# Initialisation of the narrow-block row buffer `rq` ahead of the routed expert loop with conditional row loads

A Trainium2 kernel in Tile, reviewed for correctness before it was run.

## The reference

~~~python
import numpy as np
import jax
import jax.numpy as jnp
def _softmax(x, axis=-1):
    return jax.nn.softmax(x, axis=axis)
def _gelu(x):
    return jax.nn.gelu(x, approximate=True)
def _silu(x):
    return jax.nn.silu(x)
def _sigmoid(x):
    return jax.nn.sigmoid(x)
def _layernorm(x, axis=-1, eps=1e-05):
    m = jnp.mean(x, axis=axis, keepdims=True)
    v = jnp.var(x, axis=axis, keepdims=True)
    return (x - m) / jnp.sqrt(v + eps)
def _scatter_add(tgt, idx, src, axis=0):
    return tgt.at[idx].add(src)
def _segment_sum(src, seg, n):
    return jax.ops.segment_sum(src, seg, n)
kernel_name = 'mk_gnn_ffn_d1_gnn_r16_0338d9'
def setup_inputs(seed: int=0):
    np.random.seed(seed)
    _w = jnp.asarray
    def _rec_inputs():
        import jax
        import jax.numpy as jnp
        _gk = jax.random.key(seed)
        x = -0.000364 + 1 * jax.random.normal(jax.random.fold_in(_gk, 1), (625, 768), jnp.float32)
        src = jax.random.randint(jax.random.fold_in(_gk, 2), (20000,), 0, 625, jnp.int32)
        dst = jax.random.randint(jax.random.fold_in(_gk, 3), (20000,), 0, 625, jnp.int32)
        _o = jnp.argsort(dst, stable=True)
        src = src[_o]
        dst = dst[_o]
        return (x, src, dst)
    x, src, dst = _rec_inputs()
    def _L0_gnn_setup():
        import jax, jax.numpy as jnp
        import numpy as np
        N_NODES = 1250
        N_EDGES = 10000
        IN_DIM = 768
        HID = 256
        HEADS = 4
        OUT_DIM = 768
        LN_EPS = 1e-05
        def _add_self_loops(edge_index, n):
            loop = jnp.arange(n, dtype=edge_index.dtype)
            return jnp.concatenate([edge_index, jnp.stack([loop, loop])], axis=1)
        def gat_conv(x, edge_index, W, a_src, a_dst, bias, heads, out_ch, concat):
            n = x.shape[0]
            ei = _add_self_loops(edge_index, n)
            src, dst = (ei[0], ei[1])
            xl = (x @ W).reshape(n, heads, out_ch)
            alpha_src = jnp.einsum('nhc,hc->nh', xl, a_src)
            alpha_dst = jnp.einsum('nhc,hc->nh', xl, a_dst)
            e = jax.nn.leaky_relu(alpha_src[src] + alpha_dst[dst], 0.2)
            m = jax.ops.segment_max(e, dst, num_segments=n)
            e = jnp.exp(e - m[dst])
            s = jax.ops.segment_sum(e, dst, num_segments=n)
            alpha = e / (s[dst] + 1e-16)
            msg = xl[src] * alpha[:, :, None]
            out = jax.ops.segment_sum(msg, dst, num_segments=n)
            out = out.reshape(n, heads * out_ch) if concat else out.mean(axis=1)
            return out + bias
        def layer_norm(x, g, b):
            mu = jnp.mean(x, axis=-1, keepdims=True)
            var = jnp.var(x, axis=-1, keepdims=True)
            return (x - mu) * jax.lax.rsqrt(var + LN_EPS) * g + b
        key = jax.random.key(seed)
        ks = jax.random.split(key, 16)
        s = 0.02
        HC = HID * HEADS
        return {'x': jax.random.normal(ks[0], (N_NODES, IN_DIM), jnp.float32), 'edge_index': jax.random.randint(ks[1], (2, N_EDGES), 0, N_NODES, jnp.int64 if jax.config.jax_enable_x64 else jnp.int32), 'W1': jax.random.normal(ks[2], (IN_DIM, HC), jnp.float32) * s, 'a_src1': jax.random.normal(ks[3], (HEADS, HID), jnp.float32) * s, 'a_dst1': jax.random.normal(ks[4], (HEADS, HID), jnp.float32) * s, 'b1': jnp.zeros((HC,), jnp.float32), 'g1': jnp.ones((HC,), jnp.float32), 'be1': jnp.zeros((HC,), jnp.float32), 'Wr1': jax.random.normal(ks[5], (IN_DIM, HC), jnp.float32) * s, 'br1': jnp.zeros((HC,), jnp.float32), 'W2': jax.random.normal(ks[6], (HC, OUT_DIM), jnp.float32) * s, 'a_src2': jax.random.normal(ks[7], (1, OUT_DIM), jnp.float32) * s, 'a_dst2': jax.random.normal(ks[8], (1, OUT_DIM), jnp.float32) * s, 'b2': jnp.zeros((OUT_DIM,), jnp.float32), 'g2': jnp.ones((OUT_DIM,), jnp.float32), 'be2': jnp.zeros((OUT_DIM,), jnp.float32), 'Wr2': jax.random.normal(ks[9], (HC, OUT_DIM), jnp.float32) * s, 'br2': jnp.zeros((OUT_DIM,), jnp.float32)}
    _L0_gnn_all = _L0_gnn_setup()
    _L0_gnn_in = {k: v for k, v in _L0_gnn_all.items() if k in ('W1', 'a_src1', 'a_dst1', 'b1', 'g1', 'be1', 'Wr1', 'br1', 'W2', 'a_src2', 'a_dst2', 'b2', 'g2', 'be2', 'Wr2', 'br2')}
    del _L0_gnn_all
    def _L0_ffn_setup():
        import jax, jax.numpy as jnp
        import numpy as np
        B, T, D = (2, 1024, 768)
        H, HS = (12, 64)
        E, K = (8, 1)
        DF = 4 * D
        EPS = 1e-05
        def _ln(x, g, b):
            mu = jnp.mean(x, axis=-1, keepdims=True)
            var = jnp.mean(jnp.square(x - mu), axis=-1, keepdims=True)
            return (x - mu) * jax.lax.rsqrt(var + EPS) * g + b
        key = jax.random.key(seed)
        ks = jax.random.split(key, 12)
        s = 0.02
        return {'x': jax.random.normal(ks[0], (B, T, D), dtype=jnp.float32), 'ln1_g': jnp.ones((D,), jnp.float32), 'ln1_b': jnp.zeros((D,), jnp.float32), 'ln2_g': jnp.ones((D,), jnp.float32), 'ln2_b': jnp.zeros((D,), jnp.float32), 'Wq': jax.random.normal(ks[1], (H, D, HS), jnp.float32) * s, 'Wk': jax.random.normal(ks[2], (H, D, HS), jnp.float32) * s, 'Wv': jax.random.normal(ks[3], (H, D, HS), jnp.float32) * s, 'Wp': jax.random.normal(ks[4], (D, D), jnp.float32) * s, 'bp': jnp.zeros((D,), jnp.float32), 'Wg': jax.random.normal(ks[5], (D, E), jnp.float32) * s, 'W1': jax.random.normal(ks[6], (E, D, DF), jnp.float32) * s, 'b1': jnp.zeros((E, DF), jnp.float32), 'W2': jax.random.normal(ks[7], (E, DF, D), jnp.float32) * s, 'b2': jnp.zeros((E, D), jnp.float32)}
    _L0_ffn_all = _L0_ffn_setup()
    _L0_ffn_in = {k: v for k, v in _L0_ffn_all.items() if k in ('ln1_g', 'ln1_b', 'ln2_g', 'ln2_b', 'Wq', 'Wk', 'Wv', 'Wp', 'bp', 'Wg', 'W1', 'b1', 'W2', 'b2')}
    del _L0_ffn_all
    return {'x': x, 'src': src, 'dst': dst, 'L0_gnn_W1': _L0_gnn_in['W1'], 'L0_gnn_a_src1': _L0_gnn_in['a_src1'], 'L0_gnn_a_dst1': _L0_gnn_in['a_dst1'], 'L0_gnn_b1': _L0_gnn_in['b1'], 'L0_gnn_g1': _L0_gnn_in['g1'], 'L0_gnn_be1': _L0_gnn_in['be1'], 'L0_gnn_Wr1': _L0_gnn_in['Wr1'], 'L0_gnn_br1': _L0_gnn_in['br1'], 'L0_gnn_W2': _L0_gnn_in['W2'], 'L0_gnn_a_src2': _L0_gnn_in['a_src2'], 'L0_gnn_a_dst2': _L0_gnn_in['a_dst2'], 'L0_gnn_b2': _L0_gnn_in['b2'], 'L0_gnn_g2': _L0_gnn_in['g2'], 'L0_gnn_be2': _L0_gnn_in['be2'], 'L0_gnn_Wr2': _L0_gnn_in['Wr2'], 'L0_gnn_br2': _L0_gnn_in['br2'], 'L0_ffn_ln1_g': _L0_ffn_in['ln1_g'], 'L0_ffn_ln1_b': _L0_ffn_in['ln1_b'], 'L0_ffn_ln2_g': _L0_ffn_in['ln2_g'], 'L0_ffn_ln2_b': _L0_ffn_in['ln2_b'], 'L0_ffn_Wq': _L0_ffn_in['Wq'], 'L0_ffn_Wk': _L0_ffn_in['Wk'], 'L0_ffn_Wv': _L0_ffn_in['Wv'], 'L0_ffn_Wp': _L0_ffn_in['Wp'], 'L0_ffn_bp': _L0_ffn_in['bp'], 'L0_ffn_Wg': _L0_ffn_in['Wg'], 'L0_ffn_W1': _L0_ffn_in['W1'], 'L0_ffn_b1': _L0_ffn_in['b1'], 'L0_ffn_W2': _L0_ffn_in['W2'], 'L0_ffn_b2': _L0_ffn_in['b2']}
def reference(x, src, dst, L0_gnn_W1, L0_gnn_a_src1, L0_gnn_a_dst1, L0_gnn_b1, L0_gnn_g1, L0_gnn_be1, L0_gnn_Wr1, L0_gnn_br1, L0_gnn_W2, L0_gnn_a_src2, L0_gnn_a_dst2, L0_gnn_b2, L0_gnn_g2, L0_gnn_be2, L0_gnn_Wr2, L0_gnn_br2, L0_ffn_ln1_g, L0_ffn_ln1_b, L0_ffn_ln2_g, L0_ffn_ln2_b, L0_ffn_Wq, L0_ffn_Wk, L0_ffn_Wv, L0_ffn_Wp, L0_ffn_bp, L0_ffn_Wg, L0_ffn_W1, L0_ffn_b1, L0_ffn_W2, L0_ffn_b2):
    import jax
    import jax.numpy as jnp
    def _L0_gnn_ref(x, edge_index, W1, a_src1, a_dst1, b1, g1, be1, Wr1, br1, W2, a_src2, a_dst2, b2, g2, be2, Wr2, br2):
        import jax, jax.numpy as jnp
        import numpy as np
        N_NODES = 1250
        N_EDGES = 10000
        IN_DIM = 768
        HID = 256
        HEADS = 4
        OUT_DIM = 768
        LN_EPS = 1e-05
        def _add_self_loops(edge_index, n):
            loop = jnp.arange(n, dtype=edge_index.dtype)
            return jnp.concatenate([edge_index, jnp.stack([loop, loop])], axis=1)
        def gat_conv(x, edge_index, W, a_src, a_dst, bias, heads, out_ch, concat):
            n = x.shape[0]
            ei = _add_self_loops(edge_index, n)
            src, dst = (ei[0], ei[1])
            xl = (x @ W).reshape(n, heads, out_ch)
            alpha_src = jnp.einsum('nhc,hc->nh', xl, a_src)
            alpha_dst = jnp.einsum('nhc,hc->nh', xl, a_dst)
            e = jax.nn.leaky_relu(alpha_src[src] + alpha_dst[dst], 0.2)
            m = jax.ops.segment_max(e, dst, num_segments=n)
            e = jnp.exp(e - m[dst])
            s = jax.ops.segment_sum(e, dst, num_segments=n)
            alpha = e / (s[dst] + 1e-16)
            msg = xl[src] * alpha[:, :, None]
            out = jax.ops.segment_sum(msg, dst, num_segments=n)
            out = out.reshape(n, heads * out_ch) if concat else out.mean(axis=1)
            return out + bias
        def layer_norm(x, g, b):
            mu = jnp.mean(x, axis=-1, keepdims=True)
            var = jnp.var(x, axis=-1, keepdims=True)
            return (x - mu) * jax.lax.rsqrt(var + LN_EPS) * g + b
        h0 = x
        h = gat_conv(x, edge_index, W1, a_src1, a_dst1, b1, HEADS, HID, True)
        h = layer_norm(h, g1, be1)
        h = jax.nn.relu(h)
        h = h + (h0 @ Wr1 + br1)
        h1 = h
        h = gat_conv(h, edge_index, W2, a_src2, a_dst2, b2, 1, OUT_DIM, False)
        h = layer_norm(h, g2, be2)
        h = h + (h1 @ Wr2 + br2)
        return h
    def _L0_ffn_ref(x, ln1_g, ln1_b, ln2_g, ln2_b, Wq, Wk, Wv, Wp, bp, Wg, W1, b1, W2, b2):
        import jax, jax.numpy as jnp
        import numpy as np
        B, T, D = (2, 1024, 768)
        H, HS = (12, 64)
        E, K = (8, 1)
        DF = 4 * D
        EPS = 1e-05
        def _ln(x, g, b):
            mu = jnp.mean(x, axis=-1, keepdims=True)
            var = jnp.mean(jnp.square(x - mu), axis=-1, keepdims=True)
            return (x - mu) * jax.lax.rsqrt(var + EPS) * g + b
        b, t, d = x.shape
        h = _ln(x, ln1_g, ln1_b)
        q = jnp.einsum('btd,hds->bhts', h, Wq)
        k = jnp.einsum('btd,hds->bhts', h, Wk)
        v = jnp.einsum('btd,hds->bhts', h, Wv)
        scores = jnp.einsum('bhts,bhus->bhtu', q, k) * d ** (-0.5)
        causal = jnp.tril(jnp.ones((t, t), dtype=bool))
        scores = jnp.where(causal, scores, -jnp.inf)
        att = jax.nn.softmax(scores, axis=-1)
        out = jnp.einsum('bhtu,bhus->bhts', att, v)
        out = out.transpose(0, 2, 1, 3).reshape(b, t, d)
        x = x + out @ Wp + bp
        h2 = _ln(x, ln2_g, ln2_b).reshape(-1, d)
        gate_logits = h2 @ Wg
        w, sel = jax.lax.top_k(gate_logits, K)
        w = jax.nn.softmax(w.astype(jnp.float32), axis=-1).astype(x.dtype)
        n = h2.shape[0]
        combine = jnp.zeros((n, Wg.shape[1]), x.dtype).at[jnp.arange(n)[:, None], sel].add(w)
        hid = jax.nn.relu(jnp.einsum('nd,edf->enf', h2, W1) + b1[:, None, :])
        y = jnp.einsum('enf,efd->end', hid, W2) + b2[:, None, :]
        moe = jnp.einsum('ne,end->nd', combine, y)
        return x + moe.reshape(b, t, d)
    edge_index = jnp.stack([src, dst])
    x = x + _L0_gnn_ref(_layernorm(x, axis=-1), edge_index, L0_gnn_W1, L0_gnn_a_src1, L0_gnn_a_dst1, L0_gnn_b1, L0_gnn_g1, L0_gnn_be1, L0_gnn_Wr1, L0_gnn_br1, L0_gnn_W2, L0_gnn_a_src2, L0_gnn_a_dst2, L0_gnn_b2, L0_gnn_g2, L0_gnn_be2, L0_gnn_Wr2, L0_gnn_br2)
    x = x + _L0_ffn_ref(_layernorm(x, axis=-1)[None], L0_ffn_ln1_g, L0_ffn_ln1_b, L0_ffn_ln2_g, L0_ffn_ln2_b, L0_ffn_Wq, L0_ffn_Wk, L0_ffn_Wv, L0_ffn_Wp, L0_ffn_bp, L0_ffn_Wg, L0_ffn_W1, L0_ffn_b1, L0_ffn_W2, L0_ffn_b2)[0]
    return x
_drawn_inputs = setup_inputs
def setup_inputs(seed=0):
    import zlib
    import numpy as np
    out = dict(_drawn_inputs(seed))
    spreads = {'L0_gnn_b1': (0.0, 0.1),
     'L0_gnn_g1': (1.0, 0.2),
     'L0_gnn_be1': (0.0, 0.1),
     'L0_gnn_br1': (0.0, 0.1),
     'L0_gnn_b2': (0.0, 0.1),
     'L0_gnn_g2': (1.0, 0.2),
     'L0_gnn_be2': (0.0, 0.1),
     'L0_gnn_br2': (0.0, 0.1),
     'L0_ffn_ln1_g': (1.0, 0.2),
     'L0_ffn_ln1_b': (0.0, 0.1),
     'L0_ffn_ln2_g': (1.0, 0.2),
     'L0_ffn_ln2_b': (0.0, 0.1),
     'L0_ffn_bp': (0.0, 0.1),
     'L0_ffn_b1': (0.0, 0.269),
     'L0_ffn_b2': (0.0, 0.1)}
    factors = {'L0_ffn_Wq': 8.0, 'L0_ffn_Wk': 8.0, 'L0_gnn_a_dst2': 3.244}
    for name, (base, spread) in spreads.items():
        noise = np.random.default_rng([zlib.crc32(name.encode()), seed]).standard_normal(out[name].shape)
        drawn = base * np.exp(spread * noise) if base else spread * noise
        out[name] = jnp.asarray(drawn.astype(out[name].dtype))
    for name, factor in factors.items():
        out[name] = (out[name] * factor).astype(out[name].dtype)
    return out
~~~

## The kernel before

This version read memory that it had not written, or went out of bounds:

~~~text
RuntimeError: Attempt to read data for sbuf tensor rq_7188 (id: 1310) accessed memory that's potentially conflicting with
  - h2_5355 (line 672, id: 1155)
~~~

Parts that the change does not touch are left out, as marked.

~~~python
from contextlib import ExitStack, nullcontext
import concourse.bass as bass
import concourse.tile as tile
from concourse import mybir
from concourse.bass import ds
from concourse.masks import make_identity
from concourse._compat import with_exitstack
F32 = mybir.dt.float32
F16 = mybir.dt.float16
BF16 = mybir.dt.bfloat16
I32 = mybir.dt.int32
U32 = mybir.dt.uint32
AF = mybir.ActivationFunctionType
OP = mybir.AluOpType
AX = mybir.AxisListType
PSUM = bass.MemoryType.PSUM
DRAM = bass.MemoryType.DRAM
N = 625
R = 125
T = N // R
XR = 120
D = 768
KD = D // 128
HC = 1024
KH = HC // 128
HEADS, HID = 4, 256
NE = 20000
EJ = NE // R
GJ = 4
G = EJ // GJ
GE = R * GJ
MAXIN = GE - 1
SH = (N + 1) // 2
FIELD = 4096.0
PART = 16
ROUND = 12582912.0
H, HS = 12, 64
E, DF = 8, 3072
B = 128
NS = E + N // B
SHUFFLE = (0, 3, 2, 4, 1, 5, 6, 7)
Q = 32
U = B // Q + 1
TA = 3
RE = 640
NR = E * RE + 2 * B
FC = 1024
NFC = DF // FC
NK = DF // 128
BH = E * NK // 2
BLK = FC // 128
NEG = -1.0e30
EPS = 1e-5
ORDER = mybir.DependencyInfo(mybir.DependencyClass.Sync, mybir.DependencyReason.DATA)
# ... lines 55 to 57 left out
def gnn_moe_kernel(ctx: ExitStack, tc: tile.TileContext, p, out):
    nc = tc.nc
    const = ctx.enter_context(tc.tile_pool(name="const", bufs=1))
    keep = ctx.enter_context(tc.tile_pool(name="keep", bufs=1))
    small = ctx.enter_context(tc.tile_pool(name="small", bufs=4))
    dram = ctx.enter_context(tc.tile_pool(name="dram", bufs=1, space=DRAM))
    early = ctx.enter_context(ExitStack())
    wp = early.enter_context(tc.tile_pool(name="wp", bufs=4))
    xg = dram.tile([NR, D], F32, name="xg")
    xr = dram.tile([NR, D + 1], F32, name="xr")
    xid_all = keep.tile([128, T, D + 1], F32, name="xid")
    xid = xid_all[:R]
    x = xid[:, :, :D]
    bT_all = keep.tile([128, E * NK], F32, name="bT_all")
    nc.gpsimd.iota(xid.bitcast(I32)[:, :, D:D + 1].rearrange("p t o -> p (t o)"),
                   pattern=[[R, T]], base=0, channel_multiplier=1)
    def wload(name, k, n, src):
        w = wp.tile([128, 3072], F32, tag="w", name=name)
# ... lines 76 to 85 left out
    ident = const.tile([128, 128], F32, name="ident")
    make_identity(nc, ident)
    eps = const.tile([128, 1], F32, name="eps")
    nc.vector.memset(eps, EPS)
    eps2 = const.tile([128, 1], F32, name="eps2")
    nc.vector.memset(eps2, EPS * EPS)
    nc.scalar.activation(small.tile([R, 1], F32, name="sd"), eps[:R], AF.Sqrt)
    before32 = const.tile([R, R], F32, name="before32")
# ... lines 94 to 96 left out
    before = const.tile([R, R], BF16, name="before")
    nc.vector.tensor_copy(before, before32)
    ones = const.tile([R, R], BF16, name="ones")
    nc.vector.memset(ones, 1.0)
    idr = ident[:R, :R]
    def norm_stats(a, n):
        st = small.tile([R, 2, 6], F32, name="st")
        for i in range(2):
            nc.vector.bn_stats(st[:, i, :], a[:, i * (n // 2):(i + 1) * (n // 2)])
        mv = small.tile([R, 2], F32, name="mv")
        nc.vector.bn_aggr(mv, st.rearrange("p a b -> p (a b)"))
        sd = small.tile([R, 1], F32, name="sd")
        nc.scalar.activation(sd, mv[:, 1:2], AF.Sqrt, bias=eps[:R])
        rs = small.tile([R, 1], F32, name="rstd")
# ... lines 111 to 121 left out
    with tc.tile_pool(name="gnn", bufs=1) as gp:
        C = gp.tile([R, T, N], F32, name="C")
        yT = gp.tile([128, T * D], F32, tag="yT", name="yT")[:, :KD * N]
        yT = yT.rearrange("p (k n) -> p k n", k=KD)
        xl = gp.tile([R, T, HC], F32, tag="xl", name="xl1")
        rows = gp.tile([R, HEADS, N], F32, tag="rows", name="rows1")
        al = gp.tile([R, 2, T, HEADS], F32, tag="al", name="al1")
        def load_bc(tag, v, n, eng=nc.gpsimd):
            b = gp.tile([B, D if tag == "bc4" else HC], F32, tag=tag, name=tag)
            eng.dma_start(b[:, :n], row_bcast(v, n))
            return b[:R, :n]
        def residual(t):
            pr = gp.tile([R, HC], F32, name="pr", bufs=3)
# ... lines 135 to 140 left out
        def lifted(rows, al, t, h):
            z = gp.tile([R, N], F32, name="z", bufs=4)
# ... lines 143 to 145 left out
        with tc.tile_pool(name="oneh", bufs=12) as op_, \
                tc.tile_pool(name="cps", bufs=1, space=PSUM) as cps_, \
                tc.tile_pool(name="pps", bufs=3, space=PSUM) as pps:
            bb = []
            flat = op_.tile([2 * G, GE + MAXIN], F32, name="flat", bufs=1)
# ... lines 151 to 168 left out
            for i in range(2):
                bb.append(op_.tile([BH, 128], F32, name=f"bb{i}", bufs=1))
                nc.gpsimd.dma_start(bb[i], p["L0_ffn_b1"].rearrange("e (k p) -> (e k) p", p=128)
                                    [i * BH:(i + 1) * BH, :])
            def etile(shape, name, dtype=F32):
                return op_.tile([R] + shape, dtype, name=name, bufs=1)
# ... lines 175 to 179 left out
            cps = cps_.tile([R, T, 512], F32, name="cps")
# ... lines 181 to 184 left out
            def step(at, on_act):
                o = op_.tile([R, SH + 1], F16, name="step")
# ... lines 187 to 192 left out
            def target(n, at, weight):
                o = op_.tile([R, n], F16, name=f"oh{n}", bufs=12 if n == R else 2)
# ... lines 195 to 218 left out
            pt = pps.tile([128, 512], F32, tag="p1", name="pt")
# ... lines 220 to 226 left out
            pt0 = pps.tile([128, 512], F32, tag="p1", name="pt0")
# ... lines 228 to 233 left out
            tli = op_.tile([1, G], I32, name="tli", bufs=1)
# ... lines 235 to 241 left out
            def overlaps():
                cnt = etile([T - 1], "cntg")
                for t in range(1, T):
                    below = op_.tile([R, G], F32, name="below", bufs=2)
# ... lines 246 to 253 left out
                for i, a in enumerate((past, upper, dst)):
                    r = etile([T - 1, GJ], f"rest{i}")
                    for t in range(T - 1):
                        m = op_.tile([R, GJ, G], F32, name="m_", bufs=2)
# ... lines 258 to 264 left out
            oki = op_.tile([1, 1], I32, name="oki", bufs=1)
            def examine():
                nc.vector.tensor_copy(flat[:G, GE:], ahead)
                bad = op_.tile([G, 2], F32, name="bad", bufs=1)
                for i, (d, op) in enumerate(((1, OP.is_gt), (MAXIN, OP.is_equal))):
                    m = op_.tile([G, GE], F32, name="wrong", bufs=1)
# ... lines 271 to 273 left out
                one32 = op_.tile([G, 1], F32, name="one32", bufs=1)
                nc.vector.memset(one32, 1.0)
                ptot = pps.tile([128, 512], F32, tag="p1", name="ptot")
# ... lines 277 to 280 left out
            def units():
                for t in range(T):
                    y = y0 if t == 0 else norm(t, made[-1])
                    for k in range(0, KD, 3):
                        tp = pps.tile([128, 4, 128], F32, tag="p1", name="tpy")
# ... lines 286 to 290 left out
                    for i in range(2):
                        pp = pps.tile([128, 512], F32, tag="p1", name="pp1")
# ... lines 293 to 297 left out
                    for h in range(HEADS):
                        c = slice(h * HID, (h + 1) * HID)
                        for k, b in enumerate((bs, bd)):
                            junk = op_.tile([R, HID], F32, name="junk", bufs=2)
# ... lines 302 to 305 left out
                    tp = pps.tile([128, 4, 128], F32, tag="p1", name="tpa1")
# ... lines 307 to 311 left out
                for i in range(2):
                    pp = pps.tile([128, 512], F32, tag="p1", name="ppr")
# ... lines 314 to 316 left out
            def expert_biases():
                tb = pps.tile([128, 512], F32, tag="p1", name="tb")
# ... lines 319 to 321 left out
            def norm(t, after):
                with tc.issue_after(after.ins):
                    mu, rs = norm_stats(x[:, t, :], D)
                y = op_.tile([R, D], F32, name="y", bufs=2)
# ... lines 326 to 355 left out
            def decode(t, acc=False):
                d = op_.tile([R, SH], F32, name="d", bufs=2)
                nc.scalar.copy(d, cps[:, t, 1:SH + 1])
                nc.vector.tensor_tensor(d, cps[:, t, :SH], d, op=OP.subtract)
                hi = op_.tile([R, SH], F32, name="hi", bufs=2)
# ... lines 361 to 392 left out
        sx = right.enter_context(tc.tile_pool(name="sx", bufs=1, side="right", reuse_waits="tile"))
        l1g = load_vector(sx.tile([B, D], F32, tag="xa", name="l1g"), p["L0_ffn_ln1_g"])
        l1b = load_vector(sx.tile([B, D + 1], F32, tag="ra", name="l1b")[:, :D], p["L0_ffn_ln1_b"])
        norms = keep.tile([R, T, 4], F32, name="norms")
        with tc.tile_pool(name="gw", bufs=2, reuse_waits="tile") as gw, \
                tc.tile_pool(name="gps", bufs=2, space=PSUM, reuse_waits="tile") as ps, \
                tc.tile_pool(name="hps", bufs=2, space=PSUM, reuse_waits="tile") as hps:
            def psum_half():
                return hps.tile([128, 512], F32, name="ph")
            def turn(dst, src, k, t):
                tp = ps.tile([128, 8, 128], F32, tag="p2", name="tp")
# ... lines 404 to 406 left out
            class Messages:
                def __init__(self, t, heads):
                    self.t, self.heads = t, heads
                    self.neg = gw.tile([R, N], F32, name="neg", bufs=1)
                    nc.vector.tensor_scalar(self.neg, C[:, t, :], 0.0, NEG, op0=OP.is_equal,
                                            op1=OP.mult)
                    self.tot = small.tile([R, HEADS], F32, name="tot")
                    self.z, self.zT, self.agg = {}, {}, None
                def weigh(self, h, rows, al, z=None):
                    z = z if z is not None else lifted(rows, al, self.t, h)
                    m = small.tile([R, 2], F32, name="m")
# ... lines 418 to 425 left out
                def turn(self, h):
                    tp = ps.tile([128, 8, 128], F32, tag="p2", name="tpz")
# ... lines 428 to 430 left out
                    self.zT[h] = gw.tile([R, T, R], F32, name="zT")
                    nc.scalar.copy(self.zT[h], tp[:R, :T, :R])
                def gather(self, h, pieces, xl, tag="acc"):
                    if self.agg is None:
                        self.agg = ps.tile([128, 8, 128] if tag == "p2" else [128, 1024], F32,
# ... lines 436 to 443 left out
                def inverse(self):
                    inv = small.tile([R, HEADS], F32, name="inv")
# ... lines 446 to 456 left out
            h1T = gw.tile([128, KH, N], F32, name="h1T", bufs=1)
# ... lines 458 to 466 left out
            def messages(t, between=None):
# ... lines 468 to 481 left out
                hw = gw.tile([R, HC], F32, tag="hw", name="hw1")
# ... lines 483 to 489 left out
            def project(t):
# ... lines 491 to 496 left out
                for s, b in enumerate((as2, ad2)):
                    junk = gw.tile([R, HC], F32, tag="hw", name="junk")
# ... lines 499 to 509 left out
            xl2 = gp.tile([128, T * D], F32, tag="yT", name="xl2")[:R]
            xl2 = xl2.rearrange("p (t d) -> p t d", t=T)
            al2 = gp.tile([R, 2, T, HEADS], F32, name="al2")
# ... lines 513 to 517 left out
            nc.scalar.activation(small.tile([R, 1], F32, name="sd"), eps[:R], AF.Exp)
# ... lines 519 to 533 left out
            rows2 = gp.tile([R, HEADS, N], F32, tag="rows", name="rows2")
            tp = ps.tile([128, 8, 128], F32, tag="p2", name="tpa")
# ... lines 536 to 541 left out
            def finish2(t):
                m = msgs.pop(t)
                inv = m.inverse()
                hw = gw.tile([R, HC], F32, tag="hw", name="hw2")
# ... lines 546 to 574 left out
    pos = [keep.tile([R, 1], I32, name=f"pos{t}") for t in range(T)]
    nblk = keep.tile([1, 1], I32, name="nblk")
    table = keep.tile([1, 2, NS + 1], I32, name="table")
    first = keep.tile([1, 1], I32, name="first")
    sxt = right.enter_context(tc.tile_pool(name="sxt", bufs=1, side="right", reuse_waits="tile"))
    xaT = sxt.tile([128, KD, B], F32, name="xaT")
    pool, SP, PE = mybir.EngineType.Pool, mybir.EngineType.SP, mybir.EngineType.PE
    rt = ctx.enter_context(ExitStack())
    ap = rt.enter_context(tc.tile_pool(name="rt", bufs=1, side="right", reuse_waits="tile"))
    with tc.tile_pool(name="att", bufs=1, reuse_waits="tile") as a1, \
            tc.tile_pool(name="aw", bufs=3, reuse_waits="tile") as aw, \
            tc.tile_pool(name="aps", bufs=2, space=PSUM, reuse_waits="tile") as ps:
        bp, l2g, l2b = (load_vector(ap.tile([B, D], F32, tag=n, name=n), p["L0_ffn_" + m])
                        for n, m in (("bp", "bp"), ("l2g", "ln2_g"), ("l2b", "ln2_b")))
        wg = ap.tile([128, KD, E], F32, name="wg")
        nc.gpsimd.dma_start(wg, p["L0_ffn_Wg"].rearrange("(k p) e -> p k e", p=128))
        zt = ap.tile([B, D + 1], F32, tag="zt", name="zt")
        nc.vector.memset(zt[:, :D], 0.0)
        nc.gpsimd.iota(zt.bitcast(I32)[:, D:D + 1], pattern=[[0, 1]], base=N, channel_multiplier=0)
        def head_weights(name, w, which=(0, 1)):
            got = []
            for i in which:
                t_ = wp.tile([128, 3072], F32, tag="w", name=f"{name}{i}")
# ... lines 598 to 604 left out
        def turn(dst, src, k, t):
            for a in range(0, k, 3):
                tp = ps.tile([128, 512], F32, tag="tp", name="tp")
# ... lines 608 to 612 left out
        xx = ap.tile([R, T, D], F32, name="xx")
        hT = ap.tile([128, KD, N], F32, tag="xT", name="hT")
# ... lines 615 to 618 left out
        def first_norm(t):
            st = small.tile([R, 2, 6], F32, name="st1")
# ... lines 621 to 627 left out
            hw = aw.tile([R, D], F32, tag="eT0" if t % 2 else "e", name="h", bufs=1)
# ... lines 629 to 636 left out
        xa = sx.tile([B, D], F32, tag="xa", name="xa")
        ra = sx.tile([B, D + 1], F32, tag="ra", name="ra")
        later = a1.tile([R, N], F32, name="later")
# ... lines 640 to 642 left out
        v = a1.tile([R, T, D], F32, name="v")
        w = head_weights("L0_ffn_Wv", p["L0_ffn_Wv"])
        for t in range(T):
            for i in range(2):
                pp = ps.tile([128, 512], F32, tag="p1", name="pv")
# ... lines 648 to 660 left out
        for i in range(2):
            wpj.append(a1.tile([128, KD, 384], F32, name=f"wpj{i}"))
# ... lines 663 to 665 left out
        for buf, w in ((xg, D), (xr, D + 1)):
            v_ = buf.rearrange("(p b) d -> p b d", b=nb)
            for b in range(0, nb, 8):
                n = min(8, nb - b)
                s = nc.sync.dma_start(v_[:, b:b + n, :], zt[:, None, :w].to_broadcast([B, n, w]))
                tc.add_manual_dep(s.ins, v_done.ins.name, ORDER)
        h2 = ap.tile([R, T, D], F32, tag="xT", name="h2")
        lg = ap.tile([R, T, E], F32, name="lg")
        aT = a1.tile([128, KD, N], F32, tag="aT", name="aT")
        qk = {}
        def queries_keys(j):
            i, c0 = j // 3, (j % 3) * 128
            qk[j] = [aw.tile([128, N], F32, name=n, bufs=2) for n in ("qT", "kT")]
            for dst, w, scale in ((qk[j][0], wq[i], D ** -0.5), (qk[j][1], wk[i], 1.0)):
                for a, b in ((0, SH), (SH, N)):
                    pp = ps.tile([128, 512], F32, tag="p1", name="pq")
# ... lines 682 to 696 left out
        def weigh(j, part, apart=False):
            at, bank = places(part), places(part, 512)
            qT, kT = qk[j]
            sc = [ps.tile([128, 1024], F32, tag="sc", name="sc")[:R] for h in range(2)]
# ... lines 701 to 708 left out
            e = aw.tile([R, 2, 8 * R], F32, tag="e", name="e", bufs=1)
            of = aw.tile([R, 3, T, 2], F32, name="of")
# ... lines 711 to 730 left out
        def turn_probs(j, part, tag, both=False):
            e, at = weights.pop((j, part)), places(part)
            blocks = [(t, h, u) for t in part for h in range(2) for u in range(t + 1)]
            eT = aw.tile([128, len(blocks), R], F32, tag=f"eT{tag}", name="eT", bufs=1)[:R]
            for k in range(0, len(blocks), 4):
                tp = ps.tile([128, 512], F32, tag="p1" if both and k >= 8 else "tp", name="tpe")
# ... lines 737 to 745 left out
        def mix(j, tiles, tag="p1"):
            for some in tiles:
                o = ps.tile([128, 512], F32, tag=tag, name="o")
# ... lines 749 to 758 left out
        def tile_turned(src, dst):
            for k in range(0, KD, 3):
                tp = ps.tile([128, 512], F32, tag="tp", name="tp")
# ... lines 762 to 766 left out
        def turn_rows(dst, src, ps, part, copy):
            k0, k1 = ((0, 4), (4, KD))[part]
            tp = ps.tile([128, 512], F32, tag="tp", name="tpx").rearrange("p (k r) -> p k r", k=4)
# ... lines 770 to 774 left out
        def project(t, i, cs):
            if cs[0] == 0:
                po[t, i] = ps.tile([128, 512], F32, tag="p1", name="po")
# ... lines 778 to 780 left out
            if cs[-1] == KD - 1:
                xv = xx[:, t, i * 384:(i + 1) * 384]
                nc.vector.tensor_add(xv, xv, po.pop((t, i))[:R, :384])
                if i == 0:
                    stats[t] = small.tile([R, 2, 6], F32, name="st")
                nc.vector.bn_stats(stats[t][:, i, :], xv)
                if i == 1:
                    mv = small.tile([R, 2], F32, name="mv")
                    nc.vector.bn_aggr(mv, stats[t].rearrange("p a b -> p (a b)"))
                    sd = small.tile([R, 1], F32, name="sd")
                    nc.scalar.activation(sd, mv[:, 1:2], AF.Sqrt, bias=eps[:R])
                    stats[t] = mv, sd
        def second_norm(t):
# ... lines 794 to 797 left out
            rs = small.tile([R, 1], F32, name="rstd")
# ... lines 799 to 801 left out
        def gate_turn(t):
            h2T = ap.tile([B, D + 1], F32, tag="zt", name="h2T")
            h2T = h2T[:, :KD * R].rearrange("p (k t) -> p k t", k=KD)
            h2Ts[t] = tile_turned(h2[:, t, :], h2T)
        def gate(t):
            h2T = h2Ts.pop(t)
            pl = ps.tile([128, 512], F32, tag="tp", name="pl")
# ... lines 809 to 813 left out
        ef = ap.tile([R, T], F32, name="ef")
        ei = ap.tile([R, T], I32, name="ei")
        oh = ap.tile([R, T, E], BF16, name="oh")
        io8 = ap.tile([R, E], F32, name="io8")
        nc.gpsimd.iota(io8, pattern=[[1, E]], base=0, channel_multiplier=0,
                       allow_small_or_imprecise_dtypes=True)
        origin = ap.tile([R, 1], F32, name="origin")
        def best(a):
            mx = small.tile([R, 8], F32, name="mx")
            nc.vector.max(mx, a)
            mi = small.tile([R, 8], U32, name="mi")
# ... lines 825 to 830 left out
        def choose_first():
            pc = ps.tile([128, 512], F32, tag="tp", name="pc")
            nc.tensor.matmul(pc[:R, :E], ones, oh[:, 0, :], start=True, stop=True)
            c0 = small.tile([R, E], F32, name="c0")
# ... lines 835 to 845 left out
        def send(t):
            pk = ps.tile([128, 512], F32, tag="tp", name="pk")
# ... lines 848 to 850 left out
            rank = small.tile([R, E], F32, name="rank")
            slot = small.tile([R, 1], F32, name="slot")
# ... lines 853 to 945 left out
    def piece(ew, l, c):
        (w2 if l else w1)[c] = ew.tile([128, FC // 128, D] if l else [128, KD, FC], F32,
# ... lines 948 to 958 left out
    ewa = ctx.enter_context(tc.tile_pool(name="ewa", bufs=1, reuse_waits="tile"))
    mw = ctx.enter_context(tc.tile_pool(name="mw", bufs=2, reuse_waits="tile"))
    sp = ctx.enter_context(tc.tile_pool(name="sps", bufs=2, space=PSUM, reuse_waits="tile"))
    routing = ctx.enter_context(ExitStack())
    ps = routing.enter_context(tc.tile_pool(name="rps", bufs=1, space=PSUM, reuse_waits="tile"))
# ... lines 964 to 967 left out
    hb = [mw.tile([128, 512], F32, name=f"hb{i}", bufs=1) for i in range(2)]
    hT = [mw.tile([128, 4, 128], F32, name=f"hT{c}", bufs=1) for c in range(2 * NFC)]
    pw = [sp.tile([128, 512], F32, name=f"pw{i}", bufs=1) for i in range(2)]
    rw = mw.tile([B, D + 1], F32, name="rw", bufs=1)
    iw, iq = (mw.tile([B, 1], I32, name=n, bufs=1) for n in ("iw", "iq"))
    def biases(e):
        bT = mw.tile([128, NK], F32, name="bT")
# ... lines 975 to 984 left out
    class Wide:
# ... lines 986 to 993 left out
        def into(self, c):
            M, P, C = self.M, self.P, self.C
            ph = sp.tile([128, 512], F32, name="ph")
# ... lines 997 to 1007 left out
        def turn(self, c):
            M = self.M
            tp = sp.tile([128, 4, 128], F32, tag="tp", name="tph")
# ... lines 1011 to 1043 left out
                mm = self.out_of(c)
            return mm
    def prepare(rows, idx, M):
        nc.vector.tensor_copy(idx[:M], rows.bitcast(I32)[:M, D:D + 1])
    def add_up(rows, py, M):
        P = B // M
        yv = rows[:M, :D].rearrange("p (i c) -> p i c", i=2)
        w = 384 * min(P, 4) // 4
        for i in range(2):
            for g in range(P):
                for cc in range(4 // P):
                    cs = slice(cc * w, (cc + 1) * w)
                    nc.vector.tensor_add(yv[:, i, cs], yv[:, i, cs], py[i][g * M:(g + 1) * M, cs])
    def scatter_out(rows, idx, M):
        return nc.gpsimd.indirect_dma_start(
            out=out, out_offset=bass.IndirectOffsetOnAxis(ap=idx[:M], axis=0),
            in_=rows[:M, :D], in_offset=None, bounds_check=N - 1, oob_is_err=False)
    def first_step(xT, bT, rows):
        wide = Wide(B, xT, bT)
        with tc.manual_schedule(engines={PE}):
            wide.into(0)
            begun = wide.into(1)
        yield begun
        with tc.manual_schedule(engines={PE}):
            wide.turn(0)
            wide.turn(1)
            yield wide.out_of(0)
        with tc.manual_schedule(engines={PE}):
            wide.into(2)
            wide.into(3)
            wide.turn(2)
            wide.out_of(1)
            for c in range(2, wide.n):
                if c + 2 < wide.n:
                    wide.into(c + 2)
                if c + 1 < wide.n:
                    wide.turn(c + 1)
                wide.out_of(c)
        with tc.issue_after(wide.copied.ins):
            turn_next()
            prepare(rows, iw, B)
        add_up(rows, pw, B)
        scatter_out(rows, iw, B)
        yield wide.made
    first_a = nc.values_load(first[0:1, 0:1], engines=[mybir.EngineType.DVE], min_val=0, max_val=E - 1)
    bT, _ = biases(first_a)
    step_a = first_step(xaT, bT, ra)
    for t in range(TA):
        send_sums(t)
    nc.gpsimd.dma_start(ra, xr[ds(first_e * RE + Q, B), :])
    begun = next(step_a)
    with tc.issue_after(begun.ins):
        for t in range(TA, T - 1):
            send(t)
            add_sums(t)
        gate_turn(T - 1)
        gate(T - 1)
        for t in range(TA, T - 1):
            send_sums(t)
    with tc.issue_after(next(step_a).ins):
        send(T - 1)
        add_sums(T - 1)
    pc = ps.tile([128, 512], F32, tag="p1", name="cnt")
    for i, n in ((0, T), (1, TA)):
        for s in range(n):
            nc.tensor.matmul(pc[:1, i * E:(i + 1) * E], ones[:, :1], oh[:, s, :], start=(s == 0),
                             stop=(s == n - 1))
    def row8(name, *shape, tag=None):
        return ap.tile([1, *shape], F32, name=name, tag=tag or name)
    def iota(name, pattern, *shape, base=0):
        a = row8(name, *shape)
        nc.gpsimd.iota(a, pattern=pattern, base=base, channel_multiplier=0,
                       allow_small_or_imprecise_dtypes=True)
        return a
    v = nc.vector
    rank_at = row8("rank_at", E, E)
    for i, r in enumerate(SHUFFLE):
        nc.gpsimd.memset(rank_at[:, i, :], float(r))
    down8 = iota("down8", [[-1, E]], E, base=E - 1)
    is_first = row8("is_first", E)
    v.tensor_scalar(is_first, io8[0:1, :], origin[0:1, :], None, op0=OP.is_equal)
    top = row8("top", E)
    v.scalar_tensor_tensor(top, is_first, float(8 * N), down8, op0=OP.mult, op1=OP.add)
    cnt = row8("cnt", 2, E)
    v.tensor_copy(cnt, pc[:1, :2 * E].rearrange("p (i e) -> p i e", i=2))
    key = row8("key", E)
    v.scalar_tensor_tensor(key, cnt[:, 0, :], 8.0, top, op0=OP.mult, op1=OP.add)
    above = row8("above", E, E)
    v.tensor_tensor(above, key[:, None, :].to_broadcast([1, E, E]),
                    key[:, :, None].to_broadcast([1, E, E]), op=OP.is_gt)
    rank = row8("rank", E)
    v.tensor_reduce(rank, above, AX.X, OP.add)
    send_sums(T - 1)
    v.tensor_tensor(above, rank[:, None, :].to_broadcast([1, E, E]), rank_at, op=OP.is_equal)
    mine = row8("mine8", 3, E)
    numbers = io8[0:1, :]
    v.tensor_scalar(cnt[:, 1, :], cnt[:, 1, :], float(B), None, op0=OP.min)
    v.tensor_mul(cnt[:, 1, :], cnt[:, 1, :], is_first)
    v.tensor_sub(cnt[:, 0, :], cnt[:, 0, :], cnt[:, 1, :])
    for i, a in enumerate((cnt[:, 0, :], numbers, cnt[:, 1, :])):
        m = row8(f"of{i}", E, E, tag="of")
        v.tensor_mul(m, above, a[:, None, :].to_broadcast([1, E, E]))
        v.tensor_reduce(mine[:, i, :], m, AX.X, OP.add)
    left, number, done = (mine[:, i, :] for i in range(3))
    kinds = row8("kinds", 4, E)
    units, size, n_first, odd = (kinds[:, i, :] for i in range(4))
    v.tensor_scalar(units, left, 1.0 / Q, 31.0 / 64, op0=OP.mult, op1=OP.add)
    v.tensor_scalar(units, units, ROUND, -ROUND, op0=OP.add, op1=OP.add)
    v.tensor_scalar(size, units, 0.25, 0.125, op0=OP.mult, op1=OP.add)
    v.tensor_scalar(size, size, ROUND, -ROUND, op0=OP.add, op1=OP.add)
    v.tensor_scalar(odd, units, 1.0, None, op0=OP.min)
    v.tensor_tensor(size, size, odd, op=OP.max)
    v.scalar_tensor_tensor(n_first, size, -4.0, units, op0=OP.mult, op1=OP.add)
    v.tensor_scalar(odd, n_first, 0.5, -0.25, op0=OP.mult, op1=OP.add)
    v.tensor_scalar(odd, odd, ROUND, -ROUND, op0=OP.add, op1=OP.add)
    v.scalar_tensor_tensor(odd, odd, -2.0, n_first, op0=OP.mult, op1=OP.add)
    inc = [size]
    for i in range(3):
        s = 1 << i
        a = row8(f"inc{i}", E)
        v.tensor_copy(a[:, :s], inc[-1][:, :s])
        v.tensor_add(a[:, s:], inc[-1][:, s:], inc[-1][:, :E - s])
        inc.append(a)
    inc = inc[-1]
    base = row8("base", E)
    v.tensor_sub(base, inc, size)
    v.scalar_tensor_tensor(done, number, float(RE), done, op0=OP.mult, op1=OP.add)
    v.tensor_copy(nblk, inc[:, E - 1:E])
    ios = iota("ios", [[1, NS], [0, E]], NS, E)
    ioe = iota("ioe", [[0, NS], [1, E]], NS, E)
    sel = row8("sel", NS, E)
    v.tensor_tensor(sel, inc[:, None, :].to_broadcast([1, NS, E]), ios, op=OP.is_le)
    tabf = row8("tabf", 4, NS + 1)
    v.memset(tabf, 0.0)
    who = row8("who", NS)
    v.tensor_reduce(who, sel, AX.X, OP.add)
    real = row8("real", NS)
    v.tensor_scalar(real, who, float(E), None, op0=OP.is_lt)
    v.tensor_scalar_min(who, who, float(E - 1))
    v.tensor_tensor(sel, ioe, who[:, :, None].to_broadcast([1, NS, E]), op=OP.is_equal)
    its = row8("its", 5, NS)
    for i, a in enumerate((base, n_first, odd, number, done)):
        m = row8(f"its{i}", NS, E, tag="itsof")
        v.tensor_mul(m, sel, a[:, None, :].to_broadcast([1, NS, E]))
        v.tensor_reduce(its[:, i, :], m, AX.X, OP.add)
    begin, n_first, odd, its_number, from_row = (its[:, i, :] for i in range(5))
    loc = row8("loc", 3, NS)
    at, u, w_ = (loc[:, i, :] for i in range(3))
    v.tensor_sub(at, ios[:, :, 0], begin)
    v.scalar_tensor_tensor(u, who, 0.0, real, op0=OP.is_gt, op1=OP.mult)
    v.scalar_tensor_tensor(tabf[:, 1, :NS], at, 0.0, u, op0=OP.is_equal, op1=OP.mult)
    v.scalar_tensor_tensor(u, at, 0.0, n_first, op0=OP.is_equal, op1=OP.mult)
    v.scalar_tensor_tensor(tabf[:, 2, :NS], u, 4.0, real, op0=OP.add, op1=OP.mult)
    v.scalar_tensor_tensor(u, at, 4.0, n_first, op0=OP.mult, op1=OP.add)
    v.scalar_tensor_tensor(u, at, 0.0, u, op0=OP.is_gt, op1=OP.mult)
    v.scalar_tensor_tensor(w_, at, 0.0, odd, op0=OP.is_equal, op1=OP.mult)
    v.tensor_add(u, u, w_)
    v.scalar_tensor_tensor(at, u, float(Q), from_row, op0=OP.mult, op1=OP.add)
    v.tensor_scalar(tabf[:, 3, :NS], at, float(NR - U * Q), None, op0=OP.min)
    a = tabf[:, 0, :]
    v.scalar_tensor_tensor(a[:, :NS], its_number, 2.0, tabf[:, 1, :NS], op0=OP.mult, op1=OP.add)
    w = tabf[:, 2, :NS]
    v.scalar_tensor_tensor(w, a[:, 1:], 8.0, w, op0=OP.mult, op1=OP.add)
    v.scalar_tensor_tensor(w, a[:, :NS], 128.0, w, op0=OP.mult, op1=OP.add)
    v.tensor_copy(table, tabf[:, 2:, :])
    rt.close()
    ewb = ctx.enter_context(tc.tile_pool(name="ewb", bufs=1, reuse_waits="tile"))
    loads = []
    for l, c in ((0, 1), (1, 1), (0, 2), (1, 2)):
        piece(ewb, l, c)
        loads += load_piece(first_e, l, c)
    first_load = loads[-1]
    def behind(s, first):
        tc.add_manual_dep(s.ins, first.ins.name, ORDER)
    free = xid_all.rearrange("p t d -> p (t d)")
    xb = free[:, :U * Q * KD].rearrange("p (b c) -> p b c", b=U)
    xT = free[:, U * Q * KD:2 * U * Q * KD].rearrange("p (k r) -> p k r", k=KD)
    def rows_in(row, w=None):
        rows = xg[ds(row, U * Q), :].rearrange("(b r) (q c) -> b q r c", r=Q, q=4)
        for b in range(U):
            cond = {} if w is None else dict(cond=unit(w, b))
            nc.scalar.dma_start(xb[:, b, :], rows[b], **cond)
    def unit(w, b):
        return (w >> (b + 1) // 2) & 1
    def turn_next():
        return nc.vector.transpose(xT.rearrange("p j (b r) -> p b j r", r=Q),
                                   xb.rearrange("p b (r j) -> p b j r", r=Q))
    def word(i, *engines):
        return nc.values_load(table[0:1, 0, ds(i, 1)], min_val=0, max_val=2047,
                              **(dict(engines=engines) if engines else {}))
    def row_of(i, engine):
        return nc.values_load(table[0:1, 1, ds(i, 1)], engines=[engine], min_val=0,
                              max_val=NR - U * Q)
    ACT = mybir.EngineType.Activation
    rows_in(row_of(0, ACT))
    first_made, = step_a
    right.close()
    routing.close()
    sp2 = ctx.enter_context(tc.tile_pool(name="sp2", bufs=1, space=PSUM, reuse_waits="tile"))
    pq = [sp2.tile([128, 512], F32, name=f"pq{i}") for i in range(2)]
    mq = ctx.enter_context(tc.tile_pool(name="mq", bufs=1, reuse_waits="tile"))
    rq = mq.tile([2 * Q, D + 1], F32, name="rq")
    nc.vector.memset(rq[Q:, :], 0.0)
    idle = mq.tile([1, 8], F32, name="idle")
    rs = mq.tile([2 * Q, 2, 384], F32, name="rs")
    hq = mq.tile([128, NK, Q], F32, name="hq")
    def narrow(bT, *then):
        def into(c):
            ph = sp.tile([128, 4, 128], F32, tag="tp", name="phq").rearrange("p a b -> p (a b)")[:, :BLK * Q]
            w = w1[c].rearrange("p k (j g r) -> p k j g r", g=4, r=Q)
            v = ph.rearrange("p (j r) -> p j r", r=Q)
            for k in range(KD):
                for g in range(4):
                    nc.tensor.matmul(v[g * Q:(g + 1) * Q], xT[:, k, :Q], w[:, k, :, g],
                                     start=(k == 0), stop=(k == KD - 1))
            turned = nc.vector.transpose(hq[:, c * BLK:(c + 1) * BLK], v)
            for j in range(c * BLK, (c + 1) * BLK):
                nc.scalar.activation(hq[:, j, :], hq[:, j, :], AF.Relu, bias=bT[:, j:j + 1])
            return turned
        with tc.manual_schedule(engines={PE}):
            for c in range(NFC):
                turned = into(c)
        load_first(*then)
        with tc.manual_schedule(engines={PE}):
            order = [(c, j, i) for c in range(NFC) for j in range(0, BLK, 4) for i in range(2)]
            for c, j, i in sorted(order, key=lambda o: o[0] and 1 + o[2]):
                for g in range(4):
                    nc.tensor.matmul(
                        pq[i][g * Q:(g + 1) * Q, :384], hq[:, c * BLK + j + g, :],
                        w2[c][:, j + g, i * 384:(i + 1) * 384], start=(c == 0 and j == 0),
                        stop=(c == NFC - 1 and j == BLK - 4))
        with tc.issue_after(turned.ins):
            prepare(rq, iq, Q)
        yq = rq[:, :D].rearrange("p (i c) -> p i c", i=2)
        for i in range(2):
            nc.vector.tensor_add(rs[:, i, :], yq[:, i, :], pq[i][:2 * Q, :384])
            nc.vector.tensor_add(rs[:, i, :], rs[:, i, :], pq[i][2 * Q:, :384])
            nc.vector.tensor_add(yq[:Q, i, :], rs[:Q, i, :], rs[Q:, i, :])
    word_0 = word(0, SP)
    load_first((word_0 >> 8) & 7, (word_0 >> 7) & 1)
    load_second((word_0 >> 8) & 7, (word_0 >> 7) & 1)
    n_blk = nc.values_load(nblk[0:1, 0:1], min_val=1, max_val=NS)
    sp_order.close()
    with tc.For_i(0, n_blk, 1, iteration_sync="reg_based") as i:
        w = word(i)
        then = (w >> 4) & 7, (w >> 3) & 1
        rows_in(row_of(i + 1, ACT), word(i + 1, ACT))
        row = row_of(i, pool)
        for b in (1, 3):
            s = nc.gpsimd.dma_start(rw[(b - 1) * Q:(b + 1) * Q], xr[ds(row + b * Q, 2 * Q), :],
                                    cond=unit(w, b))
            behind(s, loads[b - 1])
        nc.gpsimd.dma_start(rq[:Q], xr[ds(row, Q), :], cond=unit(w, 0))
        bT, s = biases((w >> 8) & 7)
        behind(s, first_load)
        of = {M: Wide(M, xT[:, :, Q:Q + M], bT) for M in (64, B)}
        with tc.If((w & 2) == 2) as c64:
            with tc.manual_schedule(engines={PE}):
                of[64].begin()
        with c64.Else():
            with tc.If((w & 4) == 4):
                with tc.manual_schedule(engines={PE}):
                    of[B].begin()
        with tc.If((w & 1) == 1) as c32:
            narrow(bT, *then)
        with c32.Else():
            nc.vector.memset(iq, N)
            load_first(*then)
        turn_next()
        def scatter_narrow(*others):
            s = scatter_out(rq, iq, Q)
            for o in others:
                tc.declare_no_dep(s.ins, o.ins, reason="other rows")
            behind(s, first_load)
        def finish(M):
            prepare(rw, iw, M)
            with tc.manual_schedule(engines={PE}):
                of[M].end()
            load_second(*then)
            add_up(rw, pw, M)
            s = scatter_out(rw, iw, M)
            behind(s, first_made)
            scatter_narrow(s)
        with tc.If((w & 2) == 2) as d64:
            finish(64)
        with d64.Else():
            with tc.If((w & 4) == 4) as d128:
                finish(B)
            with d128.Else():
                nc.gpsimd.dma_start(idle, xr[0:1, :8])
                load_second(*then)
                scatter_narrow()
_INS = [
    'x', 'src', 'dst', 'L0_gnn_W1', 'L0_gnn_a_src1', 'L0_gnn_a_dst1', 'L0_gnn_b1', 'L0_gnn_g1',
    'L0_gnn_be1', 'L0_gnn_Wr1', 'L0_gnn_br1', 'L0_gnn_W2', 'L0_gnn_a_src2', 'L0_gnn_a_dst2',
    'L0_gnn_b2', 'L0_gnn_g2', 'L0_gnn_be2', 'L0_gnn_Wr2', 'L0_gnn_br2', 'L0_ffn_ln1_g',
    'L0_ffn_ln1_b', 'L0_ffn_ln2_g', 'L0_ffn_ln2_b', 'L0_ffn_Wq', 'L0_ffn_Wk', 'L0_ffn_Wv',
    'L0_ffn_Wp', 'L0_ffn_bp', 'L0_ffn_Wg', 'L0_ffn_W1', 'L0_ffn_b1', 'L0_ffn_W2', 'L0_ffn_b2',
]
def kernel(**inputs):
    import numpy as _np
    import concourse.bacc as _bacc
    import concourse.tile as _tile
    from concourse import mybir as _mybir
    from concourse.bass_utils import run_bass_kernel_spmd as _run
    nc = _bacc.Bacc("TRN2", target_bir_lowering=False, num_devices=1)
    arrays, args = {}, {}
    for name in _INS:
        a = _np.ascontiguousarray(inputs[name])
        arrays[f"in_{name}_dram"] = a
        args[name] = nc.dram_tensor(f"in_{name}_dram", a.shape, _mybir.dt.from_np(a.dtype),
                                    kind="ExternalInput").ap()
    out = nc.dram_tensor("out_0_dram", (N, D), F32, kind="ExternalOutput").ap()
    with _tile.TileContext(nc) as tc:
        gnn_moe_kernel(tc, args, out)
    r = _run(nc, [arrays], core_ids=[0])
    return r.results[0]["out_0_dram"]
~~~

## The change

The expert loop handles each routed block as an optional 32-row part plus an optional 64- or 128-row part, and loads only the 32-row units that the block's table word asks for. The residual rows of the narrow part live in `rq`, which the narrow scatter reads on every trip; when there is no narrow part the indices are all `N`, so the scatter drops every row. The change clears all 64 rows of `rq` before the loop, so that the scatter always reads defined data even when the conditional load of `rq[:Q]` has been skipped.

~~~diff
--- before.py
+++ after.py
@@ -1242,9 +1242,9 @@
     sp2 = ctx.enter_context(tc.tile_pool(name="sp2", bufs=1, space=PSUM, reuse_waits="tile"))
     pq = [sp2.tile([128, 512], F32, name=f"pq{i}") for i in range(2)]
     mq = ctx.enter_context(tc.tile_pool(name="mq", bufs=1, reuse_waits="tile"))
     rq = mq.tile([2 * Q, D + 1], F32, name="rq")
-    nc.vector.memset(rq[Q:, :], 0.0)
+    nc.vector.memset(rq, 0.0)
     idle = mq.tile([1, 8], F32, name="idle")
     rs = mq.tile([2 * Q, 2, 384], F32, name="rs")
     hq = mq.tile([128, NK, Q], F32, name="hq")
     def narrow(bT, *then):
~~~

## The check

The check is the build for the chip, then a run in the instruction-level simulator with its race detector on. The run must end, and the outputs must be finite and agree with the reference within bounds. The ways it can end:

A. it passes
B. a data race: two accesses to the same memory (SBUF, PSUM or DRAM) that nothing orders, a PSUM bank conflict among them
C. a semaphore race: a wait that different increments can meet, or an increment or clear that is not ordered with a wait and can change what the wait sees
D. deadlock or hang: instructions wait on each other for ever, whether the build finds the cycle, the simulator stops, or the run times out
E. NaN or inf turns up in an output or on the way
F. wrong values: finite, but they differ from the reference by more than the check allows
G. a read of memory that was never written or still holds another tile's data, or an access out of bounds
H. the build refuses the kernel: no space, an operand or instruction that the hardware rules do not allow, or a check of the builder such as low-precision accumulation
I. the chip stops the program with an error

## The review, before the run

**The reported read.** `scatter_narrow` reads `rq[:Q, :D]` on every trip. The only load into those rows was `dma_start(rq[:Q], ..., cond=unit(w, 0))`. The refused read therefore means that trip 0 has bit 0 of its word clear. `memset(rq, 0.0)` now covers all 64 partitions and 769 columns. On such trips `memset(iq, N)` makes every index exceed `bounds_check=N - 1`, so the zeros go nowhere. This read is closed.

**The memset itself.** It starts at partition 0, is fp32 and stays inside the tile. Tile orders it after the last users of the old right-hand tiles and before the loop's DMA into `rq`. Rows 32..63 stay zero for `rs = yq + pq`, as before. No new space, semaphore or PSUM bank is involved.

**The other conditional row loads** use the same predicate, `(w >> (b + 1) // 2) & 1`. Units 1 and 2 follow bit 1, and units 3 and 4 follow bit 2.

The low bits of the word are `(u + 4) * real`, with `u = n_first = units - 4*size` on an expert's first block and 0 afterwards:
- 1 unit: size 1, word 1 (32 rows).
- 2 units: word 2 (64 rows).
- 3 units: word 3 (32 + 64).
- 4 units: word 4 (128).
- 5 units: word 5 (32 + 128).
- 6 units: size 2, word 2, then word 4.

A 128-row block thus always has bit 2 set and bit 1 clear. This must be so, because the branch tests `(w & 2) == 2` first and takes `of[B]` only in its Else.

`Wide(B, xT[:, :, Q:Q + M], bT)` needs units 1 to 4. For word 4 or 5, `unit(w, 1)` and `unit(w, 2)` are 0. Two loads are then skipped:
- `xb[:, 1]` and `xb[:, 2]` in `rows_in(row_of(i + 1, ACT), word(i + 1, ACT))`. Half of `xT` is stale, except on trip 0, whose rows are loaded unconditionally before the loop.
- `rw[0:64]` in the loop's Pool loads. `prepare(rw, iw, 128)` and `add_up` still read all 128 rows.

If an earlier trip filled `rw[0:64]`, the block adds its product to that trip's finished rows and scatters them to the old tokens again. The 64 tokens it should have served are never scattered. If no earlier trip filled it, the read touches bytes with another owner, the same fault as in `rq`.

**Does a 128-row block occur?** It needs an expert with at least 97 tokens left after the first step. The second GNN layer averages about 33 neighbours and then layer-norms, so much of its output is common to all nodes. The gate logits then carry a per-expert offset about as large as the per-token spread. The largest expert may take a third to a half of 625 tokens. The first step removes at most 128 of those, so 97 or more left somewhere is likely. Avoiding it needs a nearly even split of about 497 tokens with none above 96.

Trip 0 has bit 0 clear, so its word is 2 or 4. Word 2 leads to stale reuse and wrong values. Word 4 would make `rw` fail as an unwritten read. The earlier report named `rq` and not `rw`, which favours 2, though Pool may have reached the narrow scatter first.

**Checked and found safe.** Words 1, 2 and 3 load every row that their narrow and wide parts multiply. `iq` is written in both arms of `c32`. Every unit of `xb` is loaded without a condition before the loop, so its stale bytes are finite. The row formula `u*Q + from_row` places units correctly for 64- and 128-row blocks. The change writes no increment or wait by hand.

**Less certain.** Token rows never scattered to `out` could show as NaN instead of wrong finite values.

**Least trusted place:** `unit(w, b)` for b = 1 and 2 on a word with bit 2 set.

A 0.14, B 0.04, C 0.02, D 0.03, E 0.18, F 0.36, G 0.20, H 0.02, I 0.01

Forecast: F.

## The result

The version produced NaN or inf.

~~~text
output 0 (625, 768): relative error nan (under 2e-2 is asked for); farthest at (139, 0): nan for -1.3951263427734375; 98304 of 480000 elements are not finite
~~~

## The repair

A later version passed the same check. Against the failing version:

~~~diff
--- before.py
+++ after.py
@@ -1218,19 +1218,19 @@
     free = xid_all.rearrange("p t d -> p (t d)")
     xb = free[:, :U * Q * KD].rearrange("p (b c) -> p b c", b=U)
     xT = free[:, U * Q * KD:2 * U * Q * KD].rearrange("p (k r) -> p k r", k=KD)
     def rows_in(row, w=None):
         rows = xg[ds(row, U * Q), :].rearrange("(b r) (q c) -> b q r c", r=Q, q=4)
         for b in range(U):
             cond = {} if w is None else dict(cond=unit(w, b))
             nc.scalar.dma_start(xb[:, b, :], rows[b], **cond)
     def unit(w, b):
-        return (w >> (b + 1) // 2) & 1
+        return (w if b == 0 else (w + 2) >> 2 if b < 3 else w >> 2) & 1
     def turn_next():
         return nc.vector.transpose(xT.rearrange("p j (b r) -> p b j r", r=Q),
                                    xb.rearrange("p b (r j) -> p b j r", r=Q))
     def word(i, *engines):
         return nc.values_load(table[0:1, 0, ds(i, 1)], min_val=0, max_val=2047,
                               **(dict(engines=engines) if engines else {}))
     def row_of(i, engine):
         return nc.values_load(table[0:1, 1, ds(i, 1)], engines=[engine], min_val=0,
                               max_val=NR - U * Q)
~~~

## Why

**The fault.** The cause is the predicate `return (w >> (b + 1) // 2) & 1` in `unit`. The changed memset did not create it: the line stood in the version before, whose run stopped at the `rq` read.

The predicate makes units 1 and 2 follow bit 1 of the word, and units 3 and 4 follow bit 2. The low bits do not list units, however. They hold `(u + 4) * real`, which gives 1, 2, 3, 4 and 5 for that many remaining units on a first block, and 4 for each later block. Bit 2 means a 128-row wide part, which needs all of units 1 to 4. For words 4 and 5, bit 1 is clear, so every load that `unit` guards skips units 1 and 2.

**From there to the message.**
1. `c64.Else()` sees `(w & 4) == 4` and uses `of[B]` on all 128 wide rows.
2. The Pool loop `for b in (1, 3):` skips `rw[0:64]`; `rows_in` skips `xb[:, 1, :]` and `xb[:, 2, :]`, except for trip 0, whose `xb` is loaded without a condition.
3. `prepare(rw, iw, M)` with M = 128 still takes 128 indices from column D of `rw`. The first 64 are not this block's indices.
4. `scatter_out(rw, iw, M)` therefore never writes the 64 tokens of units 1 and 2. In the printed code only `scatter_out` writes `out`, and the simulator fills unwritten memory with NaN.

The numbers agree. 98304 / 768 is 128 whole rows. The units are rounded up, so units 1 and 2 of a 128-row part are always full, and each such block loses exactly 64 tokens. Two blocks with word 4 or 5 give 128 rows.

The NaN did not come through the product. Every unit of `xb` is loaded without a condition by `rows_in(row_of(0, ACT))` before the loop, so stale units are finite.

**The repair.** The single changed line is the new return of `unit`. Units 1 and 2 now use `(w + 2) >> 2`, and units 3 and 4 use `w >> 2`. For low bits 0 to 5, the first gives 0, 0, 1, 1, 1, 1 and the second 0, 0, 0, 0, 1, 1. Adding 2 to at most 5 gives 7, so nothing carries into the fields above. Unit 0 keeps bit 0.

Both users of `unit` for b above 0 are corrected: the `xb` loads and the `rw` loads. The third user, the `rq[:Q]` load, takes unit 0, which is unchanged. This is a cure, since the right rows are loaded and scattered, and the values then agreed with the reference.

`nc.vector.memset(rq, 0.0)` is not touched by the repair and has no part in this fault. It still answers the earlier message, because unit 0 stays conditional and the narrow scatter still reads `rq[:Q]` on every trip.

**Not settled.** The earlier message shows that trip 0 has bit 0 clear, so its word is 2 or 4; with word 4 nothing would have filled `rw[0:64]`, and this run was not stopped at an unwritten read of it, so the word is 2. If an earlier trip had filled `rw[0:64]`, its rows were also scattered again with a wrong addition. The message does not count wrong finite rows.

## On a chip

The fault would do harm on a chip too: each 128-row block leaves 64 tokens unwritten, so those rows of `out` keep whatever the buffer held, and rows left by an earlier block, where there are any, are scattered again with a wrong sum. This follows from the kernel's code; only the NaN itself belongs to the simulator's fill, and no run on a chip is shown.

## The review in hindsight

The review named the cause, the predicate for b = 1 and 2 on a word with bit 2 set, but forecast F. E stood at 0.18 against 0.36.

The step that went wrong is "Word 2 leads to stale reuse and wrong values." It followed the stale rows to the tokens they overwrite and left out the other half, which the review had already written: "The 64 tokens it should have served are never scattered." In the printed code `out` is an `ExternalOutput` with no writer but `scatter_out`. The simulator fills unwritten memory with NaN, and the check asks for finite outputs. Any token without a scatter is therefore NaN, if the run reaches its end. "Token rows never scattered to `out` could show as NaN" should have decided the letter; it was offered as a remaining doubt.

"Word 4 would make `rw` fail as an unwritten read" was right, and the run did not stop at such a read, so trip 0 had word 2.

## What to carry to other kernels

When loads become conditional, tabulate every value the control word can take against the loads it enables and the rows each branch reads; a small number packed into a word is not a bit mask with one bit per load. A memset that answers a report about one buffer says nothing of other buffers guarded by the same predicate. When rows reach the output only by an indexed scatter, ask which rows get no index: in the simulator an output row never written is NaN, which shows before any wrong finite value.
